# A change to a kernel

A Trainium2 kernel in raw Bass. Each change is traced through the code before it is run; then its result is given, and at the end why.

## The inputs

From the reference program:

~~~python
kernel_name = 'mk_metaformer_d1_conv_nhwc512_r4_fe1062'
_drawn_inputs = setup_inputs
def setup_inputs(seed: int=0):
    np.random.seed(seed)
    _w = jnp.asarray
    def _rec_inputs():
        import jax
        import jax.numpy as jnp
        _gk = jax.random.key(seed)
        x = -0.000125 + 0.9999 * jax.random.normal(jax.random.fold_in(_gk, 1), (16, 16, 16, 128), jnp.float32)
        return x
    x = _rec_inputs()
    def _L0_conv_setup():
        import jax, jax.numpy as jnp
        import numpy as np
        B, H, W, C = (16, 16, 16, 128)
        DIM, VDIM = (64, 64)
        key = jax.random.key(seed)
        ks = jax.random.split(key, 5)
        s = 0.02
        return {'x': jax.random.normal(ks[0], (B, H, W, C), jnp.float32), 'Wq': jax.random.normal(ks[1], (C, DIM), jnp.float32) * s, 'bq': jnp.zeros((DIM,), jnp.float32), 'Wk': jax.random.normal(ks[2], (C, VDIM), jnp.float32) * s, 'bk': jnp.zeros((VDIM,), jnp.float32), 'Wv': jax.random.normal(ks[3], (C, VDIM), jnp.float32) * s, 'bv': jnp.zeros((VDIM,), jnp.float32), 'Wr': jax.random.normal(ks[4], (DIM, C), jnp.float32) * s, 'br': jnp.zeros((C,), jnp.float32)}
    _L0_conv_all = _L0_conv_setup()
    _L0_conv_in = {k: v for k, v in _L0_conv_all.items() if k in ('Wq', 'bq', 'Wk', 'bk', 'Wv', 'bv', 'Wr', 'br')}
    del _L0_conv_all
    def _L0_ffn_setup():
        import jax, jax.numpy as jnp
        import numpy as np
        NUM_EXPERTS = 8
        TOP_K = 2
        key = jax.random.key(seed)
        ks = jax.random.split(key, 6)
        B, S, D, F, E = (2, 512, 128, 384, NUM_EXPERTS)
        scale = 0.02
        return {'x': jax.random.normal(ks[0], (B, S, D), dtype=jnp.float32), 'Wg': jax.random.normal(ks[1], (D, E), dtype=jnp.float32) * scale, 'W1': jax.random.normal(ks[2], (E, D, F), dtype=jnp.float32) * scale, 'W2': jax.random.normal(ks[3], (E, F, D), dtype=jnp.float32) * scale, 'W3': jax.random.normal(ks[4], (E, D, F), dtype=jnp.float32) * scale, 'b3': jax.random.normal(ks[5], (E, F), dtype=jnp.float32) * scale}
    _L0_ffn_all = _L0_ffn_setup()
    _L0_ffn_in = {k: v for k, v in _L0_ffn_all.items() if k in ('Wg', 'W1', 'W2', 'W3', 'b3')}
    del _L0_ffn_all
    return {'x': x, 'L0_conv_Wq': _L0_conv_in['Wq'], 'L0_conv_bq': _L0_conv_in['bq'], 'L0_conv_Wk': _L0_conv_in['Wk'], 'L0_conv_bk': _L0_conv_in['bk'], 'L0_conv_Wv': _L0_conv_in['Wv'], 'L0_conv_bv': _L0_conv_in['bv'], 'L0_conv_Wr': _L0_conv_in['Wr'], 'L0_conv_br': _L0_conv_in['br'], 'L0_ffn_Wg': _L0_ffn_in['Wg'], 'L0_ffn_W1': _L0_ffn_in['W1'], 'L0_ffn_W2': _L0_ffn_in['W2'], 'L0_ffn_W3': _L0_ffn_in['W3'], 'L0_ffn_b3': _L0_ffn_in['b3']}
def setup_inputs(seed=0):
    import zlib
    import numpy as np
    out = dict(_drawn_inputs(seed))
    spreads = {'L0_conv_bq': (0.0, 0.8),
     'L0_conv_bk': (0.0, 0.8),
     'L0_conv_bv': (0.0, 0.8),
     'L0_conv_br': (0.0, 0.1)}
    factors = {'L0_conv_Wq': 8.0,
     'L0_conv_Wk': 8.0,
     'L0_conv_Wv': 8.0,
     'L0_conv_Wr': 8.0,
     'L0_ffn_Wg': 8.0,
     'L0_ffn_W1': 7.884,
     'L0_ffn_W2': 7.832,
     'L0_ffn_W3': 7.863,
     'L0_ffn_b3': 8.0}
    for name, (base, spread) in spreads.items():
        noise = np.random.default_rng([zlib.crc32(name.encode()), seed]).standard_normal(out[name].shape)
        drawn = base * np.exp(spread * noise) if base else spread * noise
        out[name] = jnp.asarray(drawn.astype(out[name].dtype))
    for name, factor in factors.items():
        out[name] = (out[name] * factor).astype(out[name].dtype)
    return out
~~~

## The kernel

This version passes the check below. Parts that the changes do not touch are left out, as marked.

~~~python
from contextlib import ExitStack
import concourse.bass as bass
from concourse import mybir
F32 = mybir.dt.float32
F32R = mybir.dt.float32r
BF16 = mybir.dt.bfloat16
I32 = mybir.dt.int32
U32 = mybir.dt.uint32
ALU = mybir.AluOpType
ACT = mybir.ActivationFunctionType
AX = mybir.AxisListType
P = 128
LN_C_EPS = 1e-6
LN_T_EPS = 1e-5
def ds(start, size):
    return slice(start, start + size) if isinstance(start, int) else bass.ds(start, size)
class Step:
    def __init__(self, pair, offset):
        self.pair, self.offset = pair, offset
        self.par = offset % 2
        self.half = pair + offset // 2
        self.n = pair * 2 + offset
    def shift(self, k):
        return Step(self.pair, self.offset + k)
class Slot:
    def __init__(self, n, ring, tiles):
        self.n, self.size, self.tiles = n, ring, tiles
        self.par = n % 2
        self.ring = n % ring
        self.round = n // ring
    def shift(self, k):
        return Slot(self.n + k, self.size, self.tiles)
    def has(self, k):
        return 0 <= self.n + k < self.tiles
def build(nc, x, Wq, bq, Wk, bk, Wv, bv, Wr, br, Wg, W1, W2, W3, b3, out):
    B, H, W, C = x.shape
    TOK = B * H * W
    NT = TOK // P
    DIM = Wq.shape[1]
    VDIM = Wk.shape[1]
    E, _, F = W1.shape
    TPU = 4
    NU = NT // TPU
    IMG = H * W
    K = 2
    KF = F // P
    CE = C + E
    REGION = TOK + P
    NS = (K * TOK + E * (P - 1)) // P
    SPARE = NS - K * TOK // P
    LOADED_FIRST = 3
    TURNS = {4: {k: k - 2 for k in range(1, 8)},
# ... lines 53 to 56 left out
    FIRST_STEP = 4
    FINAL = 38
    PHASES = ((2, 0, 16), (4, 16, 32), (6, 32, 48), (7, 48, NS))
    PADS_BEHIND = 47
    MOST = max(end - first for _, first, end in PHASES)
    ROW = P + 2
    RING = 16
    RESULTS = 8
    LAST_RING = 4
    DEST, WEIGHT = P, P + 1
# ... lines 67 to 71 left out
    sorted_rows = nc.dram_tensor("sorted_rows", [E * REGION + SPARE * P, ROW], F32)
    result_rows = nc.dram_tensor("result_rows", [K * TOK + (E + SPARE) * P, P], F32)
    with ExitStack() as ctx:
        def sb(name, shape, dt=F32):
            return ctx.enter_context(nc.sbuf_tensor(name, shape, dt))
        def sem(name):
            return ctx.enter_context(nc.semaphore(name))
        bank = [ctx.enter_context(nc.psum_tensor(f"bank{i}", [P, 512], F32)) for i in range(8)]
# ... lines 80 to 123 left out
        rstd = sb("rstd", [P, 2, TPU])
        shift = sb("shift", [P, 2, TPU])
        xn = [sb(f"xn{i}", [P, TPU, C]) for i in range(2)]
        xn_t = sb("xn_t", [P, TPU * P])
# ... lines 128 to 180 left out
        act_rows = [sb(f"act_rows{i}", [P, F]) for i in range(2)]
        act_t = [sb(f"act_t{i}", [P, F]) for i in range(2)]
        UC = TPU * C
        both = sb("both", [P, NU * K * UC])
# ... lines 185 to 273 left out
        silu_ready = sem("silu_ready")
        act_ready = sem("act_ready")
        actt_ps = sem("actt_ps")
        act_t_ready = sem("act_t_ready")
        y_ps = sem("y_ps")
        y_sb = sem("y_sb")
        y_out = [sem(f"y_out{i}") for i in range(RING)]
# ... lines 281 to 284 left out
        POOL_CONSTS = 8
        RANK = 2 * CE
        COUNTS = 2 * CE
        EXPERT_LOADS = 16 * 2
        SCATTERS = K * TPU
        block = ctx.enter_context(nc.Block())
        def at_least(eng, semaphore, value):
            if not (isinstance(value, int) and value <= 0):
                eng.wait_ge(semaphore, value)
        def wait_in_front(eng, own, *waits):
            for semaphore, value in waits:
                eng.wait_ge(semaphore, value)
            eng.sem_inc(own, 1)
        def exists(u):
            return 0 <= u.n < NU
        def has_norms(m):
            return 0 <= m.n < NU + 3
        def mean_var_read(n):
            return [] if isinstance(n, int) and n <= 0 else [(shift_ready, n)]
        def wait_norms(eng, m):
            if exists(m.shift(-1)):
                eng.wait_ge(xn_ready, m.n)
            else:
                at_least(eng, tn_ready, m.n - 3)
        def run_units(iteration):
            for i in range(-3, NU + 1):
                iteration(Step(0, i))
        def slot_of_turn(i, k):
            n = TURNS.get(i.n, {}).get(k)
            return None if n is None else Slot(n, RING, NS)
        def late(s):
            return s.n >= FINAL
        def spare(s):
            return late(s) and (s.n - FINAL) % 2 == 1
        def h_of(s):
            return bank[0 if spare(s) else 5][:, 0:F]
        def g_of(s):
            return bank[1 if spare(s) else 6][:, 0:F]
        def act_t_of(s):
            return bank[2 if spare(s) else 7][:, 0:F]
        def rows_t_of(s):
            return bank[3][:, 0:P] if s.n > FINAL else bank[5][:, F:F + P]
        def experts_of_step(i):
            return {-1: (None, 0), 0: (1, 2), 1: (3, 4), 2: (5, 6), 3: (7, None)}.get(i.n, (None, None))
        def up_banks(e):
            return (bank[4], bank[5]) if e % 2 == 0 else (bank[6], bank[7])
        def wait_scattered(eng, u):
            if u.n >= 0:
                eng.wait_ge(scattered[u.par], 16 * SCATTERS * (u.half + 1))
        def pad_region(eng, e):
            n_rows = eng.value_load(count_i[0:1, e:e + 1], min_val=0, max_val=TOK)
            eng.dma_start(sorted_rows[ds(n_rows + e * REGION, P), :], pad_rows[:, e, :]).then_inc(pads_in, 16)
        @block.sync
        def _(sp):
            def load_x(u):
                at_least(sp, x_in[u.par], u.half * 16)
                sp.dma_start(x_all[:, ds(u.n * TPU, TPU), :].rearrange("p (b s) c -> p b (s c)", s=2),
                             x_tok[:, ds(u.n * 2, 2), :]).then_inc(x_in[u.par], 16)
# ... lines 343 to 348 left out
            def load_experts_of(first, last, done):
                sp.dma_start(w_raw[:, first:last, 0, :], W1[first:last].rearrange("e c f -> c e f")).then_inc(done, 16)
                sp.dma_start(w_raw[:, first:last, 1, :], W3[first:last].rearrange("e c f -> c e f")).then_inc(done, 16)
# ... lines 352 to 380 left out
            def load_results(u, k):
                at_least(sp, y_in[u.ring][k], u.round * 16)
                src = result_rows[ds(u.n * TPU * P + k * TOK, TPU * P), :]
                sp.dma_start(both[:, ds((u.n * K + k) * UC, UC)].rearrange("p (b m) -> p b m", b=2),
                             src.rearrange("(b p s) c -> p b (s c)", p=P, s=2)).then_inc(y_in[u.ring][k], 16)
            def load_half(k):
                for u in range(NU):
                    load_results(Slot(u, LAST_RING, NU), k)
# ... lines 389 to 397 left out
        def _(pe):
            def transpose_wq():
                pe.wait_ge(proj_in, 16 * 3)
                nc.tensor.transpose(bank[7][0:DIM, 0:P], wq[:], ident[:]).then_inc(wq_t_ps, 1)
            def weights_product():
                pe.wait_ge(wq_t_sb, 1)
                pe.wait_ge(wr_logits_sb, 2)
                nc.tensor.matmul(bank[3][:, 0:CE], wq_t[:], wr[:], start=True, stop=True).then_inc(wqr_ps, 1)
                pe.wait_ge(bq_wide_ready, 1)
                nc.tensor.matmul(bank[3][:, CE:2 * CE], bq_wide[:], wr[:], start=True, stop=True).then_inc(wqr_ps, 1)
            def transpose_wr():
                nc.tensor.transpose(bank[3][0:C, 0:DIM], wr[:, 0:C], ident[0:DIM, 0:DIM]).then_inc(wr_t_ps, 1)
            def mean_of_wg():
                pe.wait_ge(small_in, 16 * 3)
                pe.wait_ge(dve_consts, 2)
                nc.tensor.matmul(bank[6][:, 0:E], mean_of, wg[:], start=True, stop=True).then_inc(wg_mean_ps, 1)
            def logits_of_weights():
                pe.wait_ge(wg_mid_ready, 1)
                pe.wait_ge(wr_t_sb, 1)
                nc.tensor.matmul(bank[3][0:DIM, 2 * CE:2 * CE + E], wr_t, wg_mid[:],
                                 start=True, stop=True).then_inc(wr_logits_ps, 1)
                pe.wait_ge(br_wide_ready, 1)
                nc.tensor.matmul(bank[3][:, 2 * CE + E:2 * CE + 2 * E], br_wide, wg_mid[:],
                                 start=True, stop=True).then_inc(wr_logits_ps, 1)
            def transpose_xn(u):
                pe.wait_ge(xn_ready, u.n + 1)
                at_least(pe, exp_done, u.n)
                for t in range(TPU):
                    last = nc.tensor.transpose(bank[0][:, t * P:(t + 1) * P], xn[u.par][:, t, :], ident[:])
                last.then_inc(xnt_ps, 1)
            def project_kv(u):
                pe.wait_ge(xnt_sb, u.n + 1)
                nc.tensor.matmul(bank[0][:], wkv[:], xn_t[:], start=True, stop=True).then_inc(kv_ps, 1)
            def transpose_probs(u):
                pe.wait_ge(probs_ready, u.n + 1)
                at_least(pe, mix_sb, u.n)
                at_least(pe, count_read, sum(unit + 1 < u.n for unit, _, _ in PHASES))
                for t in range(TPU):
                    last = nc.tensor.transpose(bank[1][:, t * VDIM:(t + 1) * VDIM],
                                               probs[u.par][0:VDIM, t // 2, (t % 2) * P:(t % 2 + 1) * P],
                                               ident[0:VDIM, 0:VDIM])
                last.then_inc(pk_ps, 1)
            def weigh_tokens(u):
                pe.wait_ge(pk_sb, u.n + 1)
                for m in range(2):
                    for s in range(2):
                        last = nc.tensor.matmul(bank[1][:, 3 * P + m * VDIM:3 * P + (m + 1) * VDIM],
                                                xn[u.par][:, 2 * m + s, :],
                                                pk[:, 2 * m + s, :], start=(s == 0), stop=(s == 1))
                last.then_inc(xk_ps, 1)
            def mix_channels(u):
                pe.wait_ge(xk_sb, u.n + 1)
                at_least(pe, wqr_sb, 2)
                for m in range(2):
                    last = nc.tensor.matmul(bank[1][VDIM:P, m * CE:(m + 1) * CE],
                                            xk[:, m * VDIM:(m + 1) * VDIM], wqr[:], start=True, stop=True)
                last.then_inc(mix_ps, 1)
            def spread_br(u):
                at_least(pe, x1_ready, u.n)
                at_least(pe, x_logits_sb, min(u.n + 2, NU))
                at_least(pe, place_steps, u.n * 3 - 2)
                pe.wait_ge(br_ready, 1)
                for m in range(2):
                    nc.tensor.matmul(bank[2 + m][:, 0:2 * CE].rearrange("p (s c) -> p s c", s=2), ones_row[:],
                                     br_parts[:].unsqueeze(1).broadcast_to([P, 2, CE]), start=True, stop=False)
            def attend(u):
                pe.wait_ge(mix_sb, u.n + 1)
                for t in range(TPU):
                    m, s = t // 2, t % 2
                    o = bank[2 + m][:, s * CE:(s + 1) * CE]
                    last = nc.tensor.matmul(o, probs[u.par][VDIM:P, m, s * P:(s + 1) * P],
                                            mix[VDIM:P, m * CE:(m + 1) * CE], start=False, stop=(s == 1))
                last.then_inc(attn_ps, 1)
            def logits_of_x(u):
                at_least(pe, x1_ready, u.n - 1)
                at_least(pe, x_logits_sb, u.n)
                for t in range(TPU):
                    last = nc.tensor.matmul(bank[2][:, RANK + t * E:RANK + (t + 1) * E],
                                            xn_t[:, t * P:(t + 1) * P], wg_mid[:], start=True, stop=True)
                last.then_inc(x_logits_ps, 1)
            def count_rows(p):
                pe.wait_ge(rows_ready, PHASES[p][0] + 1)
                pe.wait_ge(mix_sb, min(PHASES[p][0] + 2, NU))
                nc.tensor.matmul(bank[1][:, COUNTS:COUNTS + E], all_ones[:], seen[:],
                                 start=True, stop=True).then_inc(counts_ps, 1)
            def rank(u):
                pe.wait_ge(member_ready, u.n + 1)
                pe.wait_ge(x1_ready, u.n + 1)
                o = bank[3][:, RANK:RANK + TPU * E]
                nc.tensor.matmul(o, earlier[:], member[:].rearrange("p t e -> p (t e)"),
                                 start=True, stop=False)
                nc.tensor.matmul(o.rearrange("p (t e) -> p t e", e=E), all_ones[:],
                                 seen[:].unsqueeze(1).broadcast_to([P, TPU, E]), start=False, stop=False)
                for t in range(TPU - 1):
                    rest = TPU - 1 - t
                    last = nc.tensor.matmul(o[:, (t + 1) * E:TPU * E].rearrange("p (t e) -> p t e", e=E), all_ones[:],
                                            member[:, t:t + 1, :].broadcast_to([P, rest, E]),
                                            start=False, stop=(rest == 1))
                last.then_inc(rank_ps, 1)
            def remake_up(e):
                pe.wait_ge(early_in if e < LOADED_FIRST else late_in, EXPERT_LOADS)
                pe.wait_ge(elim_ready, 1)
                pe.wait_ge(b3_in, 16)
                at_least(pe, up_lo_ready, e - 1)
                h, g = up_banks(e)
                nc.tensor.matmul(h[:, 0:F], elim[:], w_raw[:, e, 0, :], start=True, stop=True)
                nc.tensor.matmul(g[:, 0:F], elim[:], w_raw[:, e, 1, :], start=True, stop=False)
                nc.tensor.matmul(g[:, 0:F], b3_row[:, e, :], b3_in8[:], start=False, stop=True).then_inc(up_ps, 1)
            def keep_busy(n, o=bank[7]):
                for _ in range(n):
                    nc.tensor.matmul(o[:].rearrange("p (a b) -> p a b", a=4), all_ones[:],
                                     all_ones[:].unsqueeze(1).broadcast_to([P, 4, P]), start=True, stop=True)
            def transpose_rows(s):
                if s.n == FINAL + 1:
                    pe.wait_ge(place_steps, 3 * NU)
                pe.wait_ge(xs_in[s.ring], 16 * s.round + 16)
                nc.tensor.transpose(rows_t_of(s), xs[s.ring][:, 0:P], ident[:]).then_inc(xst_ps, 1)
            def up(s, j, e):
                w = [w_up[:, ds(e, 1), j, half, :].rearrange("p a f -> p (a f)") for half in range(2)]
                o = (h_of, g_of)[j](s)
                nc.tensor.matmul(o, xs_hi[s.par][:], w[0], start=True, stop=False)
                nc.tensor.matmul(o, xs_lo[s.par][:], w[0], start=False, stop=False)
                nc.tensor.matmul(o, xs_hi[s.par][:], w[1], start=False, stop=True).then_inc((h_ps, g_ps)[j], 1)
            def transpose_act(s):
                if s.n == FINAL + 1:
                    pe.wait_ge(x1_ready, NU)
                if s.n > FINAL:
                    pe.wait_ge(act_ready, s.n + 1)
                elif s.n == 0:
                    pe.wait_ge(act_ready, 1)
                else:
                    pe.wait_ge(act_t_ready, s.n)
                for k in range(KF):
                    last = nc.tensor.transpose(act_t_of(s)[:, k * P:(k + 1) * P],
                                               act_rows[s.par][:, k * P:(k + 1) * P], ident[:])
                last.then_inc(actt_ps, 1)
            def down(s, e):
                if s.n >= FINAL - 1:
                    pe.wait_ge(act_t_ready, s.n + 1)
                at_least(pe, y_sb, s.n)
                for k in range(KF):
                    last = nc.tensor.matmul(bank[4][:, 0:C], act_t[s.par][:, k * P:(k + 1) * P],
                                            w_down[:, ds(e, 1), k * C:(k + 1) * C].rearrange("p a c -> p (a c)"),
                                            start=(k == 0), stop=(k == KF - 1))
                last.then_inc(y_ps, 1)
            experts = {}
            def load_experts(p):
                _, first, end = PHASES[p]
                pe.wait_ge(table_ready, p + 1)
                _, values = nc.values_load_multi_w_load_instructions(
                    slot_expert[0:1, first:end], engines=(mybir.EngineType.PE,), min_val=0, max_val=E - 1,
                    skip_runtime_bounds_check_because="VectorE clamps slot_expert to 0 .. E-1 when it writes it")
                for i in list(experts):
                    if i < first - 6:
                        del experts[i]
                for i, value in enumerate(values):
                    experts[first + i] = value
            def turn(s):
                if s is None:
                    return
                if s.n == -1:
                    pe.wait_ge(up_lo_ready, E)
                    pe.wait_ge(down_in, 16 * KF)
                if s.has(-2):
                    transpose_act(s.shift(-2))
                if s.has(-3):
                    down(s.shift(-3), experts[s.n - 3])
                if s.has(0):
                    pe.wait_ge(xs_lo_ready, s.n + 1)
                if s.has(1):
                    transpose_rows(s.shift(1))
                if s.has(0):
                    if s.n == FINAL + 1:
                        pe.wait_ge(exp_done, NU)
                        pe.wait_ge(count_read, len(PHASES))
                    up(s, 0, experts[s.n])
                    if 0 < s.n <= FINAL:
                        pe.wait_ge(act_ready, s.n)
                    up(s, 1, experts[s.n])
            def iteration(i):
                later, new, old = i.shift(2), i.shift(1), i.shift(-1)
                warm_up = 0 <= i.n < FIRST_STEP
                middle, end = experts_of_step(i)
                turn(slot_of_turn(i, 0))
                if exists(i):
                    transpose_probs(i)
                if exists(old):
                    rank(old)
                if exists(new):
                    logits_of_x(new)
                for p, (unit, _, _) in enumerate(PHASES[:-1]):
                    if i.n - 2 == unit:
                        load_experts(p)
                turn(slot_of_turn(i, 1))
                if exists(i):
                    weigh_tokens(i)
                if i.n == -2:
                    transpose_wq()
                    transpose_wr()
                    mean_of_wg()
                if warm_up:
                    at_least(pe, up_lo_ready, 2 * i.n)
                    keep_busy(4)
                turn(slot_of_turn(i, 2))
                if exists(i):
                    mix_channels(i)
                if warm_up:
                    keep_busy(3)
                turn(slot_of_turn(i, 3))
                turn(slot_of_turn(i, 4))
                if exists(i):
                    spread_br(i)
                    attend(i)
                for p, (unit, _, _) in enumerate(PHASES):
                    if old.n == unit:
                        count_rows(p)
                if middle is not None:
                    remake_up(middle)
                turn(slot_of_turn(i, 5))
                if exists(later):
                    transpose_xn(later)
                if i.n == -1:
# ... lines 620 to 638 left out
        def _(act):
            for dst, src in ((wq[:], Wq), (wr[:, 0:C], Wr), (bq_col[:], bq.unsqueeze(1))):
                act.dma_start(dst, src).then_inc(proj_in, 16)
            for dst, src in ((wg[:], Wg), (br_col, br.unsqueeze(1)), (br_row[:, 0:C], br.partition_broadcast(2))):
                act.dma_start(dst, src).then_inc(small_in, 16)
            nc.scalar.preload_act_table_set("natural_log_exp_and_others")
            def copy_wq():
                act.wait_ge(wq_t_ps, 1)
                nc.scalar.activation(wq_t[:], bank[7][0:DIM, 0:P], ACT.Copy).then_inc(wq_t_sb, 1)
            def copy_products():
                act.wait_ge(wqr_ps, 2)
                nc.scalar.activation(wqr[:], bank[3][:, 0:CE], ACT.Copy).then_inc(wqr_sb, 1)
                nc.scalar.activation(bqr[:], bank[3][:, CE:2 * CE], ACT.Copy).then_inc(wqr_sb, 1)
            def copy_wr_t():
                act.wait_ge(wr_t_ps, 1)
                nc.scalar.activation(wr_t, bank[3][0:C, 0:DIM], ACT.Copy).then_inc(wr_t_sb, 1)
            def copy_logits_of_weights():
                act.wait_ge(wr_logits_ps, 2)
                nc.scalar.activation(wr[:, C:CE], bank[3][0:DIM, 2 * CE:2 * CE + E], ACT.Copy).then_inc(wr_logits_sb, 1)
                nc.scalar.activation(br_row[:, C:CE], bank[3][0:2, 2 * CE + E:2 * CE + 2 * E],
                                     ACT.Copy).then_inc(wr_logits_sb, 1)
            def round_br():
                act.wait_ge(small_in, 16 * 3)
                act.wait_ge(wr_logits_sb, 2)
                act.wait_ge(dve_consts, 3)
                nc.scalar.activation(ones_row[:], two_ones[:], ACT.Copy)
                nc.scalar.activation(br_hi[:], br_row[:], ACT.Copy).then_inc(br_hi_ready, 1)
            def normalise_x(u):
                act.wait_ge(shift_ready, u.n + 1)
                at_least(act, xk_ps, u.n - 1)
                for t in range(TPU):
                    last = nc.scalar.activation(xn[u.par][:, t, :],
                                                x_all[:, ds(u.n * TPU + t, 1), :].rearrange("p a c -> p (a c)"),
                                                ACT.Identity, bias=shift[:, 0, t:t + 1], scale=rstd[:, 0, t:t + 1])
                last.then_inc(xn_ready, 1)
            def copy_xnt(u):
                act.wait_ge(xnt_ps, u.n + 1)
                at_least(act, x_logits_ps, u.n)
                nc.scalar.activation(xn_t[:], bank[0][:], ACT.Copy).then_inc(xnt_sb, 1)
            def exp_kv(u):
                act.wait_ge(kv_bias, u.n + 1)
                at_least(act, probs_ready, u.n)
                for m in range(2):
                    last = nc.scalar.activation(exps[:, m, :], bank[0][:, m * IMG:(m + 1) * IMG], ACT.Exp,
                                                bias=exp_bias[:, m:m + 1], accum_out=exp_sum[:, m:m + 1])
                last.then_inc(exp_done, 1)
            def normalise_probs(u):
                act.wait_ge(inv_ready, u.n + 1)
                at_least(act, attn_ps, u.n - 1)
                for m in range(2):
                    last = nc.scalar.activation(probs[u.par][:, m, :], exps[:, m, :], ACT.Copy,
                                                scale=inv_sum[:, m:m + 1])
                last.then_inc(probs_ready, 1)
            def copy_pk(u):
                act.wait_ge(pk_ps, u.n + 1)
                at_least(act, xk_ps, u.n)
                nc.scalar.activation(pk[:], bank[1][:, 0:TPU * VDIM].rearrange("p (t v) -> p t v", t=TPU),
                                     ACT.Copy).then_inc(pk_sb, 1)
            def copy_xk(u):
                act.wait_ge(xk_ps, u.n + 1)
                at_least(act, mix_ps, u.n)
                nc.scalar.activation(xk[:], bank[1][:, 3 * P:4 * P], ACT.Copy).then_inc(xk_sb, 1)
            def normalise_t(u):
                act.wait_ge(shift_ready, u.n + 4)
                wait_scattered(act, u.shift(-2))
                for t in range(TPU):
                    last = nc.scalar.activation(
                        row_buf[u.par][:, t, :, 0:C - 1],
                        x1_all[:, ds(u.n * TPU + t, 1), 0:C - 1].broadcast_to([P, K, C - 1]),
                        ACT.Identity, bias=shift[:, 1, t:t + 1], scale=rstd[:, 1, t:t + 1])
                last.then_inc(tn_ready, 1)
            def round_weights(e):
                act.wait_ge(up_ps, e + 1)
                for j in range(2):
                    last = nc.scalar.activation(w_up[:, e, j, 0, :], up_banks(e)[j][:, 0:F], ACT.Copy)
                last.then_inc(up_hi_ready, 1)
            def rough_rstd(m):
                act.wait_ge(var_ready, m.n + 1)
                at_least(act, shift_ready, m.n)
                nc.scalar.activation(log_var[:], var_eps[:], ACT.Ln).then_inc(log_steps, 1)
                act.wait_ge(log_steps, m.n + 1)
                nc.scalar.activation(rough[:], log_var[:], ACT.Exp, scale=-0.5).then_inc(rough_ready, 1)
            def exp_gap(u):
                act.wait_ge(gap_ready, u.n + 1)
                nc.scalar.activation(gap_exp[:], gap_scaled[:], ACT.Exp).then_inc(gap_exp_ready, 1)
            def copy_rows_t(s):
                act.wait_ge(xst_ps, s.n + 1)
                at_least(act, g_ps, s.n - 1)
                nc.scalar.activation(xs_hi[s.par][:], rows_t_of(s), ACT.Copy).then_inc(xs_hi_ready, 1)
            def silu(s):
                act.wait_ge(h_ps, s.n + 1)
                at_least(act, act_ready, s.n - 1)
                nc.scalar.activation(silu_h[s.par][:], h_of(s), ACT.Silu).then_inc(silu_ready, 1)
            def scale_result(s):
                act.wait_ge(y_ps, s.n + 1)
                if s.has(-RESULTS):
                    last = s.shift(-RESULTS)
                    act.wait_ge(y_out[last.ring], last.round * 16 + 16)
                nc.scalar.activation(ys[s.n % RESULTS][:], bank[4][:, 0:C], ACT.Copy,
                                     scale=xs[s.ring][:, WEIGHT:WEIGHT + 1]).then_inc(y_sb, 1)
            def turn(s):
                if s is None:
                    return
                if s.has(-3):
                    scale_result(s.shift(-3))
                if s.has(1) and s.n >= FINAL:
                    copy_rows_t(s.shift(1))
                if s.has(0):
                    silu(s)
                if s.has(1) and s.n < FINAL:
                    copy_rows_t(s.shift(1))
            def iteration(i):
                later, new, old = i.shift(2), i.shift(1), i.shift(-1)
                middle, _ = experts_of_step(i)
                _, before = experts_of_step(old)
                turn(slot_of_turn(i, 0))
                if exists(i):
                    copy_pk(i)
                if i.n > FIRST_STEP:
                    nc.scalar.preload_act_table_set("natural_log_exp_and_others")
                if has_norms(later):
                    rough_rstd(later)
                if i.n < 0 and exists(later):
                    normalise_x(later)
                if i.n == -2:
                    copy_wq()
                    copy_wr_t()
                if exists(new):
                    exp_kv(new)
                if i.n == -1:
                    copy_xnt(later)
                    normalise_probs(new)
                    copy_logits_of_weights()
                    copy_products()
                    round_br()
                if exists(old):
                    exp_gap(old)
                if i.n >= FIRST_STEP:
                    nc.scalar.preload_act_table_set("silu_and_others")
                turn(slot_of_turn(i, 1))
                if exists(i):
                    copy_xk(i)
                turn(slot_of_turn(i, 2))
                if exists(old):
                    normalise_t(old)
                if before is not None:
                    round_weights(before)
                turn(slot_of_turn(i, 3))
                if i.n >= 0 and exists(later):
                    normalise_x(later)
                turn(slot_of_turn(i, 4))
                if i.n >= 0 and exists(new):
                    normalise_probs(new)
                turn(slot_of_turn(i, 5))
                turn(slot_of_turn(i, 6))
                if i.n != -1 and exists(later):
                    copy_xnt(later)
                turn(slot_of_turn(i, 7))
                if middle is not None:
                    round_weights(middle)
            run_units(iteration)
            for n in range(FINAL, NS + 3):
                turn(Slot(n, RING, NS))
            def store(u):
                act.wait_ge(res_ready, u.n + 1)
                act.dma_start(out_tok[:, ds(u.n * 2, 2), :],
                              both[:, ds((u.n * K + 1) * UC, UC)].rearrange("p (b m) -> p b m", b=2)
                              ).then_inc(out_done, 16)
            with act.Fori(0, NU // 2) as q:
                store(Step(q, 0))
                store(Step(q, 1))
            act.wait_ge(out_done, 16 * NU)
        @block.vector
        def _(dve):
            nc.vector.memset(all_ones[:], 1.0).then_inc(dve_consts, 1)
            nc.vector.memset(eps[:, 0], LN_C_EPS)
            nc.vector.memset(eps[:, 1], LN_T_EPS)
            nc.vector.memset(mean_var[:], 0.0)
            nc.vector.memset(seen[:], 0.0)
            nc.vector.memset(two_ones[:], 0.0)
            nc.vector.memset(br_parts[:].bitcast(F32), 0.0)
            nc.vector.memset(done_rows[:], 0.0)
            nc.vector.memset(mean_of, 1.0 / C).then_inc(dve_consts, 1)
            dve.wait_ge(dve_consts, 2)
            nc.vector.memset(two_ones[0:2, :], 1.0).then_inc(dve_consts, 1)
            def convert_consts():
                dve.wait_ge(pool_consts, POOL_CONSTS)
                nc.vector.tensor_copy(iota_e[:], iota_ei[:])
                nc.vector.tensor_copy(region[:], region_i[:])
                nc.vector.tensor_copy(ring_up[:], ring_upi[:])
                nc.vector.tensor_copy(slot_ids[:], slot_ids_i[:])
                nc.vector.memset(row_buf[0][:, :, :, C - 1], 1.0)
                nc.vector.memset(row_buf[1][:, :, :, C - 1], 1.0)
                nc.vector.tensor_scalar(elim[:], ident[:], ident[:, P - 1:P], None, ALU.subtract)
                nc.vector.memset(b3_row[:], 0.0).then_inc(dve_consts, 1)
                dve.wait_ge(dve_consts, 4)
# ... lines 835 to 837 left out
            def after(ins, semaphore, value):
                ins.then_inc(semaphore, 1)
                dve.wait_ge(semaphore, value)
# ... lines 841 to 860 left out
            def add_eps(m):
                at_least(dve, rough_ready, m.n)
                if exists(m):
                    dve.wait_ge(bn_c_steps, m.n * 2 + 2)
                at_least(dve, bn_t_steps, (m.n - 2) * 2)
                nc.vector.tensor_tensor(var_eps[:], mean_var[:, :, :, 1], eps[:], ALU.add).then_inc(var_ready, 1)
            def find_shift(m):
# ... lines 868 to 875 left out
                nc.vector.tensor_tensor(std_x[m.par][:], var_eps[:, 0], rstd[:, 0], ALU.mult)
                nc.vector.scalar_tensor_tensor(out=shift[:], in0=mean_var[:, :, :, 0], scalar=-1.0, in1=rstd[:],
                                               op0=ALU.mult, op1=ALU.mult).then_inc(shift_ready, 1)
            def split_br():
                dve.wait_ge(br_hi_ready, 1)
                nc.vector.tensor_tensor(br_lo[:], br_row[:], br_hi[:].bitcast(F32), ALU.subtract)
                after(nc.vector.tensor_scalar(br_first[:], br_hi[:].bitcast(F32), ident[0:2, 0:1], None, ALU.mult),
                      br_steps, 1)
                nc.vector.scalar_tensor_tensor(out=br_parts[0:2, :], in0=br_lo[:].bitcast(F32), scalar=ident[0:2, 1:2],
                                               in1=br_first[:], op0=ALU.mult, op1=ALU.add).then_inc(br_ready, 1)
            def add_mix_bias(u):
                dve.wait_ge(mix_ps, u.n + 1)
                at_least(dve, attn_ps, u.n)
                nc.vector.tensor_tensor(mix[VDIM:P, :].rearrange("p (m c) -> p m c", m=2),
                                        bank[1][VDIM:P, 0:2 * CE].rearrange("p (m c) -> p m c", m=2),
                                        bqr[VDIM:P, :].unsqueeze(1).broadcast_to([VDIM, 2, CE]),
                                        ALU.add).then_inc(mix_sb, 1)
            def max_kv(u):
                dve.wait_ge(kv_ps, u.n + 1)
                after(nc.vector.tensor_reduce(neg_max[:], bank[0][:].rearrange("p (m n) -> p m n", m=2), AX.X,
                                              ALU.max, negate=True), max_steps, u.n + 1)
                nc.vector.tensor_scalar(exp_bias[:], neg_max[:], bkv[:, 0:1], bkv[:, 0:1],
                                        ALU.subtract, ALU.add).then_inc(kv_bias, 1)
            def invert_sums(u):
                dve.wait_ge(exp_done, u.n + 1)
                at_least(dve, probs_ready, u.n)
                nc.vector.reciprocal(inv_sum[:], exp_sum[:]).then_inc(inv_ready, 1)
            def add_x(u):
                dve.wait_ge(attn_ps, u.n + 1)
                for m in range(2):
                    x = x1_all[:, ds(u.n * TPU + 2 * m, 2), :]
                    last = nc.vector.tensor_tensor(
                        x, bank[2 + m][:, 0:2 * CE].rearrange("p (s c) -> p s c", s=2)[:, :, 0:C], x, ALU.add)
                last.then_inc(x1_ready, 1)
            def scale_x_logits(u):
                dve.wait_ge(x_logits_ps, u.n + 1)
                nc.vector.tensor_tensor(x_logits[u.par][:],
                                        bank[2][:, RANK:RANK + TPU * E].rearrange("p (t e) -> p t e", e=E),
                                        std_x[u.par][:].unsqueeze(2).broadcast_to([P, TPU, E]),
                                        ALU.mult).then_inc(x_logits_sb, 1)
# ... lines 916 to 924 left out
            def choose_pair(u):
                for t in range(TPU):
                    last = nc.vector.max(top[:, t, :], logits[:, t, :])
                after(last, pick_steps, u.n * 3 + 1)
                nc.vector.tensor_tensor(gap[:], top[:, :, 1], top[:, :, 0], ALU.subtract)
            def scale_gap(u):
                dve.wait_ge(shift_ready, u.n + 4)
                nc.vector.tensor_tensor(gap_scaled[:], gap[:], rstd[:, 1], ALU.mult).then_inc(gap_ready, 1)
            def centre_wg():
                dve.wait_ge(small_in, 16 * 3)
                nc.vector.tensor_copy(br_wide, br_col.broadcast_to([C, P])).then_inc(br_wide_ready, 1)
                dve.wait_ge(wg_mean_ps, 1)
                nc.vector.tensor_tensor(wg_mid[:], wg[:], bank[6][:, 0:E], ALU.subtract).then_inc(wg_mid_ready, 1)
# ... lines 938 to 947 left out
            def split_up(e):
                dve.wait_ge(up_hi_ready, e + 1)
                for j in range(2):
                    last = nc.vector.tensor_tensor(w_up[:, e, j, 1, :], up_banks(e)[j][:, 0:F],
                                                   w_up[:].bitcast(F32)[:, e, j, 0, :], ALU.subtract)
                last.then_inc(up_lo_ready, 1)
            def weigh_and_place(u):
                rows_i = row_buf[u.par][:].bitcast(I32)
                wait_scattered(dve, u.shift(-2))
                dve.wait_ge(gap_exp_ready, u.n + 1)
                after(nc.vector.tensor_scalar(gap_den[:], gap_exp[:], 1.0, None, ALU.add), weight_steps, u.n * 2 + 1)
                after(nc.vector.reciprocal(row_buf[u.par][:, :, 0, WEIGHT], gap_den[:]), weight_steps, u.n * 2 + 2)
                nc.vector.tensor_tensor(row_buf[u.par][:, :, 1, WEIGHT], gap_exp[:], row_buf[u.par][:, :, 0, WEIGHT],
                                        ALU.mult)
                for k, way in ((0, TOK), (1, -TOK)):
                    nc.vector.scalar_tensor_tensor(
                        out=rows_i[:, :, k, DEST], in0=swapped[:], scalar=float(way),
                        in1=dest_ids[:, ds(u.n * TPU, TPU), k], op0=ALU.mult, op1=ALU.add)
                dve.wait_ge(rank_ps, u.n + 1)
                after(nc.vector.tensor_tensor(place[:], bank[3][:, RANK:RANK + TPU * E].rearrange("p (t e) -> p t e", e=E),
                                              region[:].unsqueeze(1).broadcast_to([P, TPU, E]), ALU.add),
                      place_steps, u.n * 3 + 1)
                after(nc.vector.tensor_tensor(place_of[:].rearrange("p (k t) e -> p k t e", k=K), chosen[:],
                                              place[:].unsqueeze(1).broadcast_to([P, K, TPU, E]), ALU.mult),
                      place_steps, u.n * 3 + 2)
                with nc.allow_low_precision("whole numbers below 2^24, and sums of up to four ones"):
                    nc.vector.tensor_reduce(position[u.par][:], place_of[:], AX.X, ALU.add)
                    after(nc.vector.tensor_reduce(member_sum[:], member[:].rearrange("p t e -> p e t"), AX.X, ALU.add),
                          place_steps, u.n * 3 + 3)
                nc.vector.tensor_tensor(seen[:], seen[:], member_sum[:], ALU.add).then_inc(rows_ready, 1)
            links = [0]
            def link(ins):
                links[0] += 1
                ins.then_inc(table_steps, 1)
            def linked():
                dve.wait_ge(table_steps, links[0])
            def share_rows(p):
                last = p == len(PHASES) - 1
                dve.wait_ge(counts_ps, p + 1)
                counts = bank[1][0:1, COUNTS:COUNTS + E]
                if last:
                    nc.vector.tensor_copy(count_i[:], counts).then_inc(count_ready, 1)
                link(nc.vector.tensor_scalar(count_up[:], counts, float(P - 1 if last else 0), None, ALU.add))
                linked()
                dve.sem_inc(count_read, 1)
                link(nc.vector.tensor_single_scalar(tiles_i[:], count_up[:], P.bit_length() - 1,
                                                    ALU.arith_shift_right))
                linked()
                nc.vector.tensor_scalar(skip_part[:], tiles_i[:], -float(P), float(REGION), ALU.mult, ALU.add)
                link(nc.vector.scalar_tensor_tensor(out=more_rows[:], in0=tiles_i[:], scalar=float(P),
                                                    in1=done_rows[:, 0:E], op0=ALU.mult, op1=ALU.subtract))
                linked()
                nc.vector.tensor_tensor(skip_rows[:], skip_part[:], done_rows[:, 1:E + 1], ALU.add)
                link(nc.vector.tensor_tensor(more_upto[:], up_to[:], more_rows[:].unsqueeze(1).broadcast_to([1, E, E]),
                                             ALU.mult))
                linked()
                link(nc.vector.tensor_reduce(more_end[:], more_upto[:], AX.X, ALU.add))
            def fill_slots(p):
                last = p == len(PHASES) - 1
                _, first, end = PHASES[p]
                n = end - first
                linked()
                nc.vector.tensor_tensor(taken[0][:], more_rows[:], more_end[:], ALU.subtract)
                link(nc.vector.tensor_tensor(past[:, 0:n], more_end[:].unsqueeze(1).broadcast_to([1, n, E]),
                                             slot_ids[:, 0:n].unsqueeze(2).broadcast_to([1, n, E]), ALU.is_le))
                linked()
                nc.vector.tensor_scalar(taken[1][:], taken[0][:], float(n * P), 0.0, ALU.add, ALU.max)
                nc.vector.tensor_reduce(slot_e[:, 0:n], past[:, 0:n], AX.X, ALU.add)
                link(nc.vector.tensor_tensor(past_rows[:, 0:n], past[:, 0:n],
                                             skip_rows[:].unsqueeze(1).broadcast_to([1, n, E]), ALU.mult))
                linked()
                nc.vector.tensor_tensor(taken[2][:], taken[1][:], more_rows[:], ALU.min)
                nc.vector.tensor_scalar(slot_expert[:, first:end], slot_e[:, 0:n], float(E - 1), None, ALU.min)
                link(nc.vector.tensor_reduce(slot_off[:, 0:n], past_rows[:, 0:n], AX.X, ALU.add))
                linked()
                link(nc.vector.scalar_tensor_tensor(out=slot_row[:, first:end], in0=slot_off[:, 0:n],
                                                    scalar=done_rows[:, 0:1], in1=slot_ids[:, 0:n],
                                                    op0=ALU.add, op1=ALU.add))
                linked()
                dve.sem_inc(table_ready, 1)
                if not last:
                    nc.vector.tensor_tensor(done_rows[:, 0:E], done_rows[:, 0:E], taken[2][:], ALU.add)
            def count_first_half():
                link(nc.vector.tensor_tensor(before_last[:], ring_up[:],
                                             more_end[:, E - 2:E - 1].broadcast_to([1, RING]), ALU.add))
                linked()
                link(nc.vector.tensor_single_scalar(ring_tiles[:], before_last[:], (P * RING).bit_length() - 1,
                                                    ALU.arith_shift_right))
                linked()
                nc.vector.tensor_scalar(first_half[:], ring_tiles[:], 1.0, 16.0, ALU.max,
                                        ALU.mult).then_inc(half_table, 1)
            def split_rows(s):
                dve.wait_ge(xs_hi_ready, s.n + 1)
                nc.vector.tensor_tensor(xs_lo[s.par][:], rows_t_of(s), xs_hi[s.par][:].bitcast(F32),
                                        ALU.subtract).then_inc(xs_lo_ready, 1)
            def gated(s):
                dve.wait_ge(silu_ready, s.n + 1)
                dve.wait_ge(g_ps, s.n + 1)
                at_least(dve, actt_ps, s.n - 1)
                nc.vector.tensor_tensor(act_rows[s.par][:], silu_h[s.par][:], g_of(s),
                                        ALU.mult).then_inc(act_ready, 1)
            def copy_act_t(s):
                dve.wait_ge(actt_ps, s.n + 1)
                at_least(dve, y_ps, s.n - 1)
                nc.vector.tensor_copy(act_t[s.par][:], act_t_of(s)).then_inc(act_t_ready, 1)
            def turn(s):
                if s is None:
                    return
                if s.has(-2):
                    copy_act_t(s.shift(-2))
                if s.has(1):
                    split_rows(s.shift(1))
                if s.has(0):
                    gated(s)
            def iteration(i):
                later, new, old = i.shift(2), i.shift(1), i.shift(-1)
                middle, _ = experts_of_step(i)
                _, before = experts_of_step(old)
                phase = [p for p, (unit, _, _) in enumerate(PHASES) if old.n == unit]
                turn(slot_of_turn(i, 0))
                if i.n < 0 and has_norms(later):
                    find_shift(later)
                if exists(new):
                    max_kv(new)
                if i.n >= 0 and has_norms(later):
                    find_shift(later)
                if exists(old):
                    scale_gap(old)
                turn(slot_of_turn(i, 1))
                if exists(new):
                    scale_x_logits(new)
                if i.n == -1:
                    stats_of_x(i.shift(3))
                    add_eps(i.shift(3))
                turn(slot_of_turn(i, 2))
                if exists(new):
                    invert_sums(new)
                if i.n == -1:
                    convert_consts()
                    split_br()
                if exists(old):
                    weigh_and_place(old)
                turn(slot_of_turn(i, 3))
                if exists(i):
                    add_mix_bias(i)
                turn(slot_of_turn(i, 4))
                if i.n != -1 and exists(i.shift(3)):
                    stats_of_x(i.shift(3))
                turn(slot_of_turn(i, 5))
                if exists(i):
                    add_logits(i)
                    choose_pair(i)
                    add_x(i)
                for p in phase:
                    share_rows(p)
                turn(slot_of_turn(i, 6))
                if exists(i):
                    stats_of_x1(i)
                if i.n != -1 and has_norms(i.shift(3)):
                    add_eps(i.shift(3))
                if i.n == -2:
                    dve.wait_ge(proj_in, 16 * 3)
                    nc.vector.tensor_copy(bq_wide[:], bq_col[:].broadcast_to([DIM, P])).then_inc(bq_wide_ready, 1)
                    dve.wait_ge(kv_in, 16 * 4)
                    centre_wg()
                for p in phase:
                    fill_slots(p)
                turn(slot_of_turn(i, 7))
                if exists(i):
                    choose_experts(i)
                for e in (before, middle):
                    if e is not None:
                        split_up(e)
            run_units(iteration)
            for n in range(FINAL, NS + 3):
                turn(Slot(n, RING, NS))
                if n == FINAL:
                    count_first_half()
            def add_half(u, k, done):
                x1 = x1_all[:, ds(u.n * TPU, TPU), :].rearrange("p t c -> p (t c)")
                y = both[:, ds((u.n * K + k) * UC, UC)]
                dve.wait_ge(y_in[u.ring][k], u.round * 16 + 16)
                if k == 1:
                    dve.wait_ge(half_ready, NU)
                nc.vector.tensor_tensor(y if k == 1 else x1, x1, y, ALU.add).then_inc(done, 1)
            for k, done in ((0, half_ready), (1, res_ready)):
                for u in range(NU):
                    add_half(Slot(u, LAST_RING, NU), k, done)
        @block.gpsimd
        def _(pool):
            nc.gpsimd.memset(ident[:], 0.0)
            nc.gpsimd.memset(earlier[:], 1.0)
            nc.gpsimd.memset(pad_rows[:], 0.0).then_inc(pool_steps, 1)
            pool.wait_ge(pool_steps, 1)
            nc.gpsimd.affine_select(out=ident[:], in_=ident[:], compare_op=ALU.not_equal, fill=1.0, base=0,
                                    pattern=[[-1, P]], channel_multiplier=1).then_inc(pool_consts, 1)
            nc.gpsimd.affine_select(out=earlier[:], in_=earlier[:], compare_op=ALU.is_gt, fill=0.0, base=0,
                                    pattern=[[1, P]], channel_multiplier=-1).then_inc(pool_consts, 1)
            nc.gpsimd.iota(iota_ei[:], [[1, E]], base=0, channel_multiplier=0).then_inc(pool_consts, 1)
            nc.gpsimd.iota(region_i[:], [[REGION, E]], base=0, channel_multiplier=0).then_inc(pool_consts, 1)
# ... lines 1148 to 1163 left out
            def scatter_result(s):
                wait_in_front(pool, waited_pool, (y_sb, s.n + 1))
                nc.gpsimd.indirect_dma_start(
                    out=result_rows.ap(),
                    out_offset=bass.IndirectOffsetOnAxis(ap=xs[s.ring][:].bitcast(I32)[:, DEST:DEST + 1], axis=0),
                    in_=ys[s.n % RESULTS][:], in_offset=None).then_inc(y_out[s.ring], 16)
            def turn(s):
                if s is None:
                    return
                if s.has(-4):
                    scatter_result(s.shift(-4))
            def iteration(i):
                old = i.shift(-1)
                for k in range(8):
                    turn(slot_of_turn(i, k))
                    if exists(old) and 3 <= k < 7:
                        scatter_rows(old, 2 * (k - 3), 2 * (k - 2))
# ... lines 1181 to 1183 left out
INPUTS = ("x", "L0_conv_Wq", "L0_conv_bq", "L0_conv_Wk", "L0_conv_bk", "L0_conv_Wv", "L0_conv_bv", "L0_conv_Wr",
          "L0_conv_br", "L0_ffn_Wg", "L0_ffn_W1", "L0_ffn_W2", "L0_ffn_W3", "L0_ffn_b3")
def kernel(**inputs):
# ... lines 1187 to 1191 left out
    for name in INPUTS:
        a = np.ascontiguousarray(inputs[name])
        arrays[f"{name}_dram"] = a
        args.append(nc.dram_tensor(f"{name}_dram", a.shape, mybir.dt.from_np(a.dtype), kind="ExternalInput").ap())
    out = nc.dram_tensor("out_dram", inputs["x"].shape, F32, kind="ExternalOutput").ap()
# ... lines 1197 to 1200 left out
~~~

## The check

Each version is built for the chip and then run in the instruction-level simulator with its race detector on. The run must end, and the outputs must be finite and agree with the reference within bounds. A version can fail by a data race, a semaphore race, a deadlock, NaN or inf, wrong values, a read of memory that it has not written, or a refusal by the build. The simulator fills memory that was never written with NaN and refuses most reads of bytes that still belong to an earlier tile.

## Change 1, to the kernel above

~~~diff
--- before.py
+++ after.py
@@ -526,6 +526,7 @@
                 elif s.n == 0:
                     pe.wait_ge(act_ready, 1)
                 else:
+                    pe.wait_ge(act_ready, s.n + 1)
                     pe.wait_ge(act_t_ready, s.n)
                 for k in range(KF):
                     last = nc.tensor.transpose(act_t_of(s)[:, k * P:(k + 1) * P],
@@ -729,6 +730,10 @@
                 act.wait_ge(h_ps, s.n + 1)
                 at_least(act, act_ready, s.n - 1)
                 nc.scalar.activation(silu_h[s.par][:], h_of(s), ACT.Silu).then_inc(silu_ready, 1)
+            def copy_act_t(s):
+                act.wait_ge(actt_ps, s.n + 1)
+                at_least(act, y_ps, s.n - 1)
+                nc.scalar.activation(act_t[s.par][:], act_t_of(s), ACT.Copy).then_inc(act_t_ready, 1)
             def scale_result(s):
                 act.wait_ge(y_ps, s.n + 1)
                 if s.has(-RESULTS):
@@ -741,6 +746,8 @@
                     return
                 if s.has(-3):
                     scale_result(s.shift(-3))
+                if s.has(-2):
+                    copy_act_t(s.shift(-2))
                 if s.has(1) and s.n >= FINAL:
                     copy_rows_t(s.shift(1))
                 if s.has(0):
@@ -1046,15 +1053,9 @@
                 at_least(dve, actt_ps, s.n - 1)
                 nc.vector.tensor_tensor(act_rows[s.par][:], silu_h[s.par][:], g_of(s),
                                         ALU.mult).then_inc(act_ready, 1)
-            def copy_act_t(s):
-                dve.wait_ge(actt_ps, s.n + 1)
-                at_least(dve, y_ps, s.n - 1)
-                nc.vector.tensor_copy(act_t[s.par][:], act_t_of(s)).then_inc(act_t_ready, 1)
             def turn(s):
                 if s is None:
                     return
-                if s.has(-2):
-                    copy_act_t(s.shift(-2))
                 if s.has(1):
                     split_rows(s.shift(1))
                 if s.has(0):
~~~

### Trace

1. Hunks in order.
 - PE `transpose_act`, middle branch (0 < s.n <= FINAL): adds `pe.wait_ge(act_ready, s.n + 1)` before the `act_t_ready` wait.
 - ACT: new `copy_act_t`, reads bank 7 or bank 2, writes `act_t[par]`, waits `actt_ps` and `y_ps`, increments `act_t_ready`.
 - ACT `turn`: calls it for s-2, after `scale_result(s-3)` and before `copy_rows_t` and `silu`.
 - DVE: removes the definition and the call, with its waits on `actt_ps` and `y_ps`.

2. Operands. `activation(act_t[..][:], act_t_of(s), ACT.Copy)` reads [128, 384] F32 of PSUM and writes F32 SBUF. ScalarE may read PSUM, and the Trainium skill's page on activation LUTs puts copy in every table set, so neither preloaded set breaks it. The values stay an fp32 copy. Legal.

3. Is `act_rows` written before `transpose_act(s)` reads it? The old `act_t_ready >= s.n` meant `copy_act_t(s-1)` in DVE turn s+1, behind `gated(s)` in turn s. That implication has left with the copy. For s=1, `act_ready >= 2` now means `gated(0)` and `gated(1)`; for s=20, 21; for s=38, 39. For s=0 and s>38 the direct `act_ready` wait was already there. Closed by the added line.

4. Bank 7 reuse up to FINAL: `transpose_act(20)` waits `act_t_ready >= 20`, the completed ACT copy of slot 19. Only ACT increments it now, once per slot, in order. Slot 0 follows `pe.wait_ge(up_lo_ready, E)` from turn -1, so the expert products in bank 7 have been read.

5. Reuse past FINAL, where no `act_t_ready` wait precedes the transpose. Slot 39 takes bank 2, slot 40 bank 7, slot 41 bank 2. Does `transpose_act(40)` overwrite bank 7 before copy 38 reads it? It waits `act_ready >= 41`, thus `gated(40)`, which waits `silu_ready >= 41`. `silu(40)` stands in ACT turn 40 behind `copy_act_t(38)`. ScalarE is strict FIFO, and the increment fires at silu's completion, so the copy is finished. The last slot, NS = (8192+1016)//128 = 71, is 70: `silu(70)` follows copy 68. Slot 39's first use of bank 2 has `x1_ready >= NU`. All ordered.

6. `act_t` data. `down(20)` has no `act_t_ready` wait of its own, but PE turn 23 runs `transpose_act(21)` first with `act_t_ready >= 21`, the copy of slot 20. From slot 37 on, `down` waits `act_t_ready >= s.n + 1`. Overwrite: copy 20 waits `y_ps >= 19`, so `down(18)` has finished with the same parity.

7. Did PE rely on the old DVE order for g and h banks? `up(40)` reuses bank 5/6 from slot 38; PE turn 40 first runs `transpose_act(38)`, now waiting `act_ready >= 39`, so `gated(38)` and hence `silu(38)` are done. `up(41)` follows `transpose_act(39)` with `act_ready >= 40`. Below FINAL, `up(s,1)` waits `act_ready >= s.n`, and `xs_lo_ready >= s.n + 1` leads through `copy_rows_t(s)` to `silu(s-1)`. Closed.

8. Lost DVE waits. `gated(s)` overwrites `act_rows` and keeps `at_least(dve, actt_ps, s.n - 1)`, the same value the removed copy of s-2 waited for. The `y_ps` wait protected only `act_t`, which DVE no longer writes. `split_rows(s+1)` overwrites `xs_lo` after `xs_hi_ready`, whose producer waits `g_ps >= s`, covering `up(s-1)`.

9. Cycle? In turn 20 ACT's `scale_result(17)` needs `down(17)`; PE issues `transpose_act(18)` before that, so copy 18's `actt_ps >= 19` is already being met. `transpose_act(18)` needs copy 17 from ACT turn 19 and `gated(18)` from DVE turn 18, both earlier. First trip: ACT turn 2 needs `transpose_act(0)`, which needs only `gated(0)`. Past FINAL, `down(37)` in PE turn 40 needs copy 37 from ACT turn 39. Turns 71 and 72 copy slots 69 and 70; `down(70)` in turn 73 gets `act_t_ready >= 71`, and `scale_result(70)` follows. PE turn s already depended on ACT turn s-1 through `xs_lo_ready`, so interleaved unit work gains no backward edge.

10. Left-out lines include `load_rows` and the PE iteration's tail; no printed line of those parts touches `act_t_ready`.

11. The riskiest access is `transpose_act(40)` on bank 7 against ACT's copy of slot 38. It is closed by `dve.wait_ge(silu_ready, s.n + 1)` in `gated` together with ACT order. The other lost implication is restored by the new `act_ready` wait. The forecast is a pass.

Verdict before the run: it passes the check (chance of passing: 93 in 100).

### Result

The version passed the check. It also gave the right result on a Trainium2 chip.

## Why change 1 passed

A near version failed with a data race:

~~~text
RaceCondition: Single-core race (core 0)
READ(act_rows0) without proper synchronization with prior op WRITE(act_rows0) which is DVE instruction #639, but this READ is only synchronized with DVE instructions through #638.
Prior Instruction I-8845 : DVE TensorTensor wait:S[actt_ps]>=37 out=[dt.float32@act_rows0_set:[[384, 128], [1, 384]]] in=[dt.float32@both_set+512:[[8192, 128], [1, 384]], dt.float32@bank6_set:[[512, 128], [1, 384]]] op=AluOpType.mult  update:S[act_ready]++1
[cut]
~~~

From that version to this one:

~~~diff
--- before.py
+++ after.py
@@ -527,4 +527,5 @@
                     pe.wait_ge(act_ready, 1)
                 else:
+                    pe.wait_ge(act_ready, s.n + 1)
                     pe.wait_ge(act_t_ready, s.n)
                 for k in range(KF):
~~~

Moving `copy_act_t` to ACT removed an implied order. Formerly `pe.wait_ge(act_t_ready, s.n)` reached the DVE copy of slot s-1, issued behind `gated(s)`. Now it reaches an ACT copy, behind `silu(s)` only, and silu precedes `gated(s)`.

For slots 1 to 37 another wait still covers the read. PE turn s+1 runs `if 0 < s.n <= FINAL: pe.wait_ge(act_ready, s.n)`, which there asks for `act_ready >= s+1` before turn s+2 transposes slot s. Turn 39 skips it, and slot 38 still misses the `s.n > FINAL` branch. So slot 38 rests on the added `pe.wait_ge(act_ready, s.n + 1)`, value 39.

The near version lacks exactly that line. Its message names I-8845, a DVE multiply with `wait:S[actt_ps]>=37`, `bank6` as input and `act_rows0` as output. In `gated`, `s.n - 1 = 37` gives s = 38, even parity and bank 6. The unsynchronised READ is likely the slot 38 `nc.tensor.transpose`; the message as cut does not print the reader. The rule, from code and message: a wait orders only what its incrementing instruction itself follows.

The trace in hindsight. The forecast was right. Step 3 decided it: the implication lost with the DVE copy and restored by the added line. It did not see that slots 1 to 37 stay covered by the wait in `up`'s turn, so only slot 38 hangs on the line.

Step 5 is false: "no `act_t_ready` wait precedes the transpose". `down(38)` in PE turn 41 waits `act_t_ready >= 39` before turn 42 issues `transpose_act(40)`. Step 11 therefore ranks a doubly guarded access as riskiest; the near run points to `act_rows0` at slot 38.

The pass settles in the simulator the cycle doubt of step 9 and the bank doubts of steps 5 and 7; the chip run gave the right result. Step 10 names a `load_rows` that no printed line shows; the left-out lines, the PE iteration's tail among them, stayed unread.

To carry over. When a copy moves to another engine, list every wait on its semaphore and find which earlier work of the old engine that wait also covered. Test the boundary slot where a neighbouring guard such as `0 < s.n <= FINAL` stops and the next branch has not begun.
